# A change to a kernel

A Trainium2 kernel in raw Bass for eight cores. Each change is traced through the code before it is run; then its result is given, and at the end why.

## The inputs

The reference program's inputs, by name, type and shape, before any split over the cores:

~~~text
x: float32 [8, 128, 256]
ctx_2048: float32 [8, 128, 256]
mask_BxS2_bk0: bool [8, 128]
L0_xattn_W_qkv: float32 [768, 256]
L0_xattn_W_o: float32 [256, 256]
L0_xattn_beta_q: float32 []
L0_xattn_beta_k: float32 []
L0_xattn_gate: float32 []
L0_xattn_log_tau: float32 []
L0_ffn_gate_w: float32 [256, 8]
L0_ffn_w1: float32 [8, 256, 128]
L0_ffn_b1: float32 [8, 128]
L0_ffn_w2: float32 [8, 128, 256]
L0_ffn_b2: float32 [8, 256]
L0_ffn_shared_w1: float32 [256, 256]
L0_ffn_shared_b1: float32 [256]
L0_ffn_shared_w2: float32 [256, 256]
L0_ffn_shared_b2: float32 [256]
L1_xattn_Wq: float32 [256, 256]
L1_xattn_Wk: float32 [256, 256]
L1_xattn_Wv: float32 [256, 256]
L1_ffn_gate_w: float32 [8, 256]
L1_ffn_w1: float32 [8, 256, 176]
L1_ffn_w3: float32 [8, 256, 176]
L1_ffn_w2: float32 [8, 176, 256]
L1_ffn_sw1: float32 [256, 352]
L1_ffn_sw3: float32 [256, 352]
L1_ffn_sw2: float32 [352, 256]
L2_ffn_router_w: float32 [64, 256]
L2_ffn_gate_up_proj: float32 [64, 128, 256]
L2_ffn_down_proj: float32 [64, 256, 64]
L2_ffn_shared_gate_w: float32 [64, 256]
L2_ffn_shared_up_w: float32 [64, 256]
L2_ffn_shared_down_w: float32 [256, 64]
L2_ffn_shared_expert_gate_w: float32 [1, 256]
L3_xattn_Wh: float32 [2, 128, 128]
L3_xattn_wg_w: float32 [256, 256]
L3_xattn_wo_w: float32 [256, 256]
L3_xattn_gn_gamma: float32 [256]
L3_xattn_gn_beta: float32 [256]
L3_ffn_w_gate: float32 [256, 8]
L3_ffn_w_gate_up: float32 [8, 256, 256]
L3_ffn_w_down: float32 [8, 128, 256]
L3_ffn_w_sh_gate_up: float32 [256, 1024]
L3_ffn_w_sh_down: float32 [512, 256]
~~~

## The kernel

This version passes the check below. Parts that the changes do not touch are left out, as marked.

~~~python
from contextlib import ExitStack
import concourse.bass as bass
from concourse import mybir
F32 = mybir.dt.float32
F32R = mybir.dt.float32r
U8 = mybir.dt.uint8
ALU = mybir.AluOpType
ACT = mybir.ActivationFunctionType
AX = mybir.AxisListType
P = 128
D = 256
K = D // P
CORES = 8
B = 8
SQ = P // B
T = B * P
LN_EPS = 1e-5
RMS_EPS = 1e-6
GN_EPS = 1e-3
HEADS1 = 32
HD1 = D // HEADS1
G4 = 4 * HD1
GROUPS1 = D // G4
PAIR = 2 * SQ
STEP = 3 * SQ
HALF = HEADS1 // K
ROWS = P // 2
QUART = HALF // 2
TASKS = [(0, 1, True), (1, 1, True), (2, 1, True), (4, 1, False), (3, 1, True), (5, 1, False), (6, 2, False)]
TASK_BANKS = [0, 1, 0, 4, 1, 0, 1]
SORT_TASKS, GAP_TASK, END_TASK = [0, 1, 2], 3, 4
TASKS_AFTER = [[5], [6]]
TURNS_AFTER = [[], [0], [1], [2], [3]]
CENTRED_FIRST = 5
SUMS_AFTER = {0: (0, 3), 2: (3, 6), 3: (6, 8)}
CLIP = 54
NEG = -3.0e38
class Ffn:
    def __init__(self, experts, unit, shared, gate_rows, top, up, act, widths, shared_last=False):
        self.experts, self.gate_rows, self.top, self.up, self.act = experts, gate_rows, top, up, act
        rows = [(unit, e) for e in range(experts)]
        rows = rows + [(shared, experts)] if shared_last else [(shared, None)] + rows
        edges = [sum(u for u, _ in rows[:i]) for i in range(len(rows) + 1)]
        self.groups, at = [], 0
        for width in widths:
            cut = [(max(a, at), min(b, at + width), e) for a, b, (_, e) in zip(edges, edges[1:], rows)]
            self.groups.append(Group(up, at, width, [(a - at, b - a, e) for a, b, e in cut if b > a]))
            at += width
        assert at == edges[-1]
class Group:
    def __init__(self, up, first, width, segments):
        self.up, self.first, self.width, self.segments = up, first, width, segments
        self.chunks = [(a, min(P, width - a)) for a in range(0, width, P)]
        self.down_at = up * K * width
        self.down_cols = len(self.chunks) * D
        self.cols = self.down_at + self.down_cols
FFN = [
    Ffn(8, 128, 256, 8, 2, 1, ACT.Gelu, [256, 512, 384, 128]),
    Ffn(8, 176, 352, 8, 2, 2, ACT.Silu, [352, 512, 512, 256, 128]),
    Ffn(64, 64, 64, 65, 8, 2, ACT.Silu, [512] * 7 + [384, 192], shared_last=True),
    Ffn(8, 128, 512, 8, 2, 2, ACT.Silu, [512, 512, 384, 128]),
]
GROUPS = [g for f in FFN for g in f.groups]
BASE = [sum(len(f.groups) for f in FFN[:n]) for n in range(len(FFN) + 1)]
MAXW = 512
DOWNW = max(g.down_cols for g in GROUPS)
SPLIT0 = BASE[1]
POOL_SPLIT = [BASE[1], BASE[1] + 1, BASE[1] + 2]
UP_SEMS, DOWN_SLOTS = 8, 4
WARM_START = 6
WARM_SUM = [0, 0]
WARM_TURN = [0, 0, 5, 0, 1, 1, 3, 1]
WARM_TURNED = [1, 1, 1, 1, 1, 0, 1, 1]
WARM_QUERIES, WARM_GROUP_NORM = 1, 2
WH_AT = 3 * K * D
WHT_AT = WH_AT + K * P
GATE_AT = []
# ... lines 78 to 81 left out
REST_W = _at
F0_HIDDEN = sum(g.width for g in FFN[0].groups)
EARLY = 2 * K * D + 2 * K * D + F0_HIDDEN + 5 * B * HEADS1
RING, HIGHS = 12800, 8192
EARLY_AT = RING - EARLY
KF_AT = HIGHS - K * T - B * D
def places(sizes, room):
    spans, at = [], 0
    for n in sizes:
        at = 0 if at + n > room else at
        spans.append((at, at + n))
        at += n
    over = [max([j for j in range(i) if spans[j][0] < b and spans[j][1] > a], default=None) for i, (a, b) in enumerate(spans)]
    return spans, over
RING_SPANS, RING_OVER = places([g.down_at for g in GROUPS], RING)
HIGH_SPANS, HIGH_OVER = places([g.down_at for g in GROUPS[SPLIT0:]], HIGHS)
LATER_LOADS = sorted([(RING_OVER[g], 0, g) for g in range(11, len(GROUPS))] + [(g - DOWN_SLOTS + 2, 1, g) for g in range(8, len(GROUPS))])
SPLIT_BLOCKS = [2 * n + 1 for n in range(1, len(FFN))]
def program(nc, x_in, ident_in, coef_in, attn0_in, ctx_t, ctx_n, kv_in, rest_in, mask_in, b1_in, b2_in,
            gamma_in, beta_in, decay_in, headmask_in, w_in, out):
    with ExitStack() as ctx:
        def sb(name, shape, dt=F32):
            return ctx.enter_context(nc.sbuf_tensor(name, shape, dt))
        def sem(name):
            return ctx.enter_context(nc.semaphore(name))
# ... lines 107 to 112 left out
        ident = sb("ident", [P, P])
        spare = sb("spare", [P, P])
        early = ExitStack()
        def sb_early(name, shape):
            return early.enter_context(nc.sbuf_tensor(name, shape, F32))
# ... lines 118 to 123 left out
        with nc.sbuf_tensor("up_ring", [P, RING], F32) as up_ring:
# ... lines 125 to 127 left out
        turned_keys.enter_context(nc.sbuf_tensor("highs_only", [P, KF_AT], F32))
        kf = turned_keys.enter_context(nc.sbuf_tensor("kf", [P, B, D], F32))
        kt = turned_keys.enter_context(nc.sbuf_tensor("kt", [P, K, T], F32))
# ... lines 131 to 134 left out
        cn = sb("cn", [P, B, D + 1])
        rest_w = sb("rest_w", [P, REST_W])
        g3 = sb("g3", [P, 2, P])
        down_ring = sb("down_ring", [P, DOWN_SLOTS, DOWNW])
        b2 = sb("b2", [FFN[0].experts + 1, D])
        gb = sb("gb", [P, 2 * D])
        gam, bet = gb[:, 0:D], gb[:, D:2 * D]
        gb_row = sb("gb_row", [1, 2 * D])
        ones_r = sb("ones_r", [1, P], F32R)
        dec = sb("dec", [P, 2 * SQ])
        masku, maskf, maskb = sb("masku", [P, P], U8), sb("maskf", [P, P]), sb("maskb", [P, P])
        valid = sb("valid", [P, 1])
        rstd_s = sb("rstd_s", [P, 1])
        headmask = sb("headmask", [P, HALF + SQ])
        rowmask = sb("rowmask", [P, QUART])
        cvec, cwork = sb("cvec", [P, 4]), sb("cwork", [P, 8])
        qt = sb("qt", [P, K, P])
        qd = sb("qd", [P, K, B * STEP])
        ed = sb("ed", [P, B * STEP])
        sc, work, ex, ep = (sb(n, [P, P]) for n in ("sc", "work", "ex", "ep"))
        top, negm, esum, rsum = sb("top", [P, 56]), sb("negm", [P, 1]), sb("esum", [P, 1]), sb("rsum", [P, 1])
        avt = sb("avt", [P, K, P])
        with nc.sbuf_tensor("ksq", [P, B, D], F32) as ksq:
            pass
        v3 = sb("v3", [P, B, D])
        with nc.sbuf_tensor("wo_c", [P, K, D + 1], F32) as wo_c, nc.sbuf_tensor("shifted", [P, D + 1], F32) as shifted, \
                nc.sbuf_tensor("wbet_t", [P, K, P], F32) as wbet_t:
            pass
        vo = sb("vo", [P, B, GROUPS1, 2 * G4])
        qsq, qn = sb("qsq", [P, D]), sb("qn", [P, D])
        qss, q_y, q_a, q_b, q_h = (sb(n, [P, HEADS1]) for n in ("qss", "q_y", "q_a", "q_b", "q_h"))
        minus_means, wo_means = sb("minus_means", [P, B]), sb("wo_means", [P, K])
        rms_eps, unused = sb("rms_eps", [P, 1]), sb("unused", [P, 1])
        with nc.sbuf_tensor("b1_row", [1, F0_HIDDEN], F32) as b1_row:
            pass
        rr = sb("rr", [P, K, 2, 4, P])
        with nc.sbuf_tensor("avn", [P, D], F32) as avn:
            pass
        y1, r1 = sb("y1", [P, D]), sb("r1", [P, HEADS1])
        with nc.sbuf_tensor("b1_h", [1, F0_HIDDEN], F32R) as b1_h, nc.sbuf_tensor("b1_l", [1, F0_HIDDEN], F32R) as b1_l:
            pass
        phase1 = ExitStack()
        e1 = phase1.enter_context(nc.sbuf_tensor("e1", [P, 4, 512], F32))
        qx = phase1.enter_context(nc.sbuf_tensor("qx", [P, K, B // 2, QUART, 2 * SQ], F32))
# ... lines 179 to 182 left out
        a_own = sb("a_own", [P, 2 * P])
        a1, at = sb("a1", [P, 2 * SQ]), sb("at", [P, 2 * SQ])
        lg, le, gates, m8 = sb("lg", [P, 65]), sb("le", [P, 65]), sb("gates", [P, 65]), sb("m8", [P, 8])
        nlm, gsum, grec, gone = (sb(n, [P, 1]) for n in ("nlm", "gsum", "grec", "gone"))
        gt = sb("gt", [FFN[0].experts + 1, P])
        ps = ctx.enter_context(nc.psum_tensor("ps", [P, 8, 512], F32))
        ld_wo = sem("ld_wo")
        ld_ct, ld_kv = [sem(f"ld_ct{k}") for k in range(K)], [sem(f"ld_kv{k}") for k in range(K)]
        ld_x, ld_ident, ld_a0, ld_cn, ld_rest, ld_gates, ld_b1, ld_b2, ld_coef, ld_gb = (sem(n) for n in (
            "ld_x", "ld_ident", "ld_a0", "ld_cn", "ld_rest", "ld_gates", "ld_b1", "ld_b2", "ld_coef", "ld_gb"))
        ld_dec, ld_mask, ld_headmask = sem("ld_dec"), sem("ld_mask"), sem("ld_headmask")
        b1_hi, b1_lo, b1_ps, b1_ready, gb_ps, gb_ready = (sem(n) for n in (
            "b1_hi", "b1_lo", "b1_ps", "b1_ready", "gb_ps", "gb_ready"))
        up_loaded = [sem(f"up_loaded{s}") for s in range(UP_SEMS)]
        down_loaded = [sem(f"down_loaded{s}") for s in range(DOWN_SLOTS)]
        stored = sem("stored")
        const_ready, dve_step = sem("const_ready"), sem("dve_step")
        mv_ready, rstd_ready, xn_ready, x_added = (sem(n) for n in ("mv_ready", "rstd_ready", "xn_ready", "x_added"))
        spare_ready, ones_ready = sem("spare_ready"), sem("ones_ready")
        coef_exp, g3_ps, g3_ready = sem("coef_exp"), sem("g3_ps"), sem("g3_ready")
        xt_ps, xt_ready = [sem("xt_ps0"), sem("xt_ps1")], [sem("xt_ready0"), sem("xt_ready1")]
        qd_ready = [sem("qd_ready0"), sem("qd_ready1")]
        q_ps, z3_ps = [sem("q_ps0"), sem("q_ps1")], [sem("z3_ps0"), sem("z3_ps1")]
        sc_ps = sem("sc_ps")
        negm_ready, ex_ready, ep_ready, ept_ps, ed_ready = (sem(n) for n in (
            "negm_ready", "ex_ready", "ep_ready", "ept_ps", "ed_ready"))
        v3_ps, v3_ready, diag_zero = sem("v3_ps"), sem("v3_ready"), sem("diag_zero")
        kss_ready, key_roots, xth_ps = sem("kss_ready"), sem("key_roots"), sem("xth_ps")
        qss_ready, qrs_ready = sem("qss_ready"), sem("qrs_ready")
        avn_ready, avt_ps = sem("avn_ready"), sem("avt_ps")
        av_ps, y_ps = sem("av_ps"), sem("y_ps")
# ... lines 214 to 232 left out
        def rest(n, k):
            return rest_w[:, (n * K + k) * D:(n * K + k + 1) * D]
        w_out = rest_w[:, 2 * K * D:3 * K * D].rearrange("p (k d) -> p k d", k=K)
        def router(n, k):
            a = GATE_AT[n] + k * FFN[n].gate_rows
            return rest_w[:, a:a + FFN[n].gate_rows]
        def weights(g, a, b):
            first = RING_SPANS[g][0]
            return up_ring[:, first + a:first + b]
        def low_halves(g, a, b):
            first = RING_SPANS[g][0]
            return low_ring[:, first + a:first + b]
        def highs(g, a, b):
            first = HIGH_SPANS[g - SPLIT0][0]
            return high_ring[:, first + a:first + b]
        def halves_of(g):
            n = GROUPS[g].down_at
            return (0, n // 2), (n // 2, n)
        def loaded(g):
            return up_loaded[g % UP_SEMS], 16 * (g // UP_SEMS + 1)
        def lows(g):
            return len([i for i in range(SPLIT0, g + 1) if i not in POOL_SPLIT])
        def pool_lows(g):
            return len([i for i in range(SPLIT0, g + 1) if i in POOL_SPLIT])
        def row_spans(group):
            full = sum(P for _, size in group.chunks if size == P)
            spans = [(group.width - full, slice(full, full + P))] if full < group.width else []
            return spans + ([(P, slice(0, full))] if full else [])
        def xt_count(block):
            return block + 1 if block < 4 else block
        def keys(b):
            return slice(b * P, (b + 1) * P)
        def batches(j):
            b, n, _ = TASKS[j]
            return slice(b, b + n)
        def tasks_for(first, end):
            return max(j for j, (b, n, _) in enumerate(TASKS) if b < end and b + n > first) + 1
        def with_values(j):
            return len([t for t in TASKS[:j + 1] if t[2]])
        def own(windows):
            if len(windows.shape) == 3:
                return windows.rearrange("p k (b t) -> p k b t", t=STEP)[:, :, :, 0:SQ]
            return windows.rearrange("p (b t) -> p b t", t=STEP)[:, :, 0:SQ]
        def window(b):
            a = b * STEP - b % 2 * SQ
            return slice(a, a + PAIR)
        def pair(b):
            return slice(b // 2 * PAIR, (b // 2 + 1) * PAIR)
        UNITS = [(c, w) for c in range(K) for w in range(B // 2)]
        def mixed(c, r):
            return (rr[:, c, r, :, :].rearrange("p h (b t) -> p h b t", t=SQ),
                    ps[:, 4 + 2 * c + r, :].rearrange("p (b h t) -> p h b t", b=B, h=4))
        LAST_UNIT = len(UNITS) - 1
        def unit_heads(u):
            return [slice(0, QUART), slice(QUART, HALF)] if u == LAST_UNIT else [slice(0, HALF)]
        def score_banks(u):
            return 2 * (u % 2)
        def mixes(c, r):
            return 4 * c + 4 + (r if c == K - 1 else 0)
        B1_BANKS = [(0, slice(1024, F0_HIDDEN)), (1, slice(0, 512)), (4, slice(512, 1024))]
        GATE_BANK, UP_BANK, HT_BANK, Y_BANK, X_BANK = 0, 2, 4, 6, 7
        Q_BANKS, AV_BANKS, Z_BANKS = [2, 5], [5, 3], [0, 3]
        TOKEN_BANKS = [UP_BANK, X_BANK]
        HEAD_BANKS, TURN_BANKS, OUT_BANK = [2, 5], [5, 3], 1
# ... lines 297 to 299 left out
        def _(sp):
            sp.dma_start(x[:, :], x_in).then_inc(ld_x, 16)
            sp.dma_start(ident[:, :], ident_in).then_inc(ld_ident, 16)
            sp.dma_start(attn0_w[:, 0, :, :].rearrange("p k d -> p (k d)"), attn0_in[:, 0:K * D]).then_inc(ld_a0, 16)
            for k in range(K):
                sp.dma_start(ct[:, k, :], ctx_t[k * P:(k + 1) * P, :]).then_inc(ld_ct[k], 16)
            for k in range(K):
                sp.dma_start(kv_w[:, k, :], kv_in[:, k * 2 * D:(k + 1) * 2 * D]).then_inc(ld_kv[k], 16)
            sp.dma_start(cn[:, :, 0:D], ctx_n.rearrange("b p d -> p b d")).then_inc(ld_cn, 16)
            sp.dma_start(attn0_w[:, 1, :, :].rearrange("p k d -> p (k d)"), attn0_in[:, K * D:2 * K * D]).then_inc(ld_wo, 16)
            sp.dma_start(rest_w[:, GATE_AT[0]:], rest_in[:, GATE_AT[0]:]).then_inc(ld_gates, 16)
            KV_AT = EARLY_AT + 2 * K * D + F0_HIDDEN
            def load_up(g):
                n, (a, b) = GROUPS[g].down_at, RING_SPANS[g]
                if RING_OVER[g] is not None:
                    sp.wait_ge(up_ps, RING_OVER[g] + 1)
                if b > EARLY_AT:
                    sp.wait_ge(y_ps, 1)
                if b > EARLY_AT + 2 * K * D:
                    sp.wait_ge(z_ready, SPLIT0)
                if b > KV_AT:
                    sp.wait_ge(vals_ps, 2)
                if b > KV_AT + 2 * K * D:
                    sp.wait_ge(sk_ready, 2 * len(UNITS) if b > RING - B * HEADS1 else 1)
                sp.dma_start(weights(g, 0, n), w_in[g][:, 0:n]).then_inc(loaded(g)[0], 16)
            def load_down(g):
                a, n, last = GROUPS[g].down_at, GROUPS[g].down_cols, g - DOWN_SLOTS
                if last >= 0:
                    sp.wait_ge(dn_ps, last + 1)
                sp.dma_start(down_ring[:, g % DOWN_SLOTS, 0:n], w_in[g][:, a:a + n]).then_inc(down_loaded[g % DOWN_SLOTS], 16)
            load_up(0)
            load_up(1)
            load_down(0)
            sp.dma_start(b2[:, :], b2_in).then_inc(ld_b2, 16)
            load_up(2)
            load_down(1)
            load_up(3)
            load_down(2)
            load_up(4)
            sp.dma_start(rest_w[:, 0:GATE_AT[0]], rest_in[:, 0:GATE_AT[0]]).then_inc(ld_rest, 16)
            sp.dma_start(headmask[:, :], headmask_in).then_inc(ld_headmask, 16)
            load_down(3)
            load_up(5)
            sp.dma_start(masku[:, :], mask_in).then_inc(ld_mask, 16)
            sp.dma_start(dec[:, :], decay_in).then_inc(ld_dec, 16)
            sp.dma_start(gb_row[:, 0:D], gamma_in.rearrange("(o c) -> o c", o=1)).then_inc(ld_gb, 16)
            sp.dma_start(gb_row[:, D:2 * D], beta_in.rearrange("(o c) -> o c", o=1)).then_inc(ld_gb, 16)
            load_up(6)
            load_up(7)
            load_down(4)
            load_down(5)
            load_up(8)
            load_down(6)
            load_down(7)
            load_up(10)
            load_up(9)
            for _, second, g in LATER_LOADS:
                if second:
                    load_down(g)
                else:
                    load_up(g)
            sp.wait_ge(x_added, 4)
            sp.dma_start(out, x[:, :]).then_inc(stored, 16)
            sp.wait_ge(stored, 16)
        @block_.gpsimd
        def _(pool):
            pool.memset(mhalf[:, :], -0.5).then_inc(const_ready, 1)
            pool.memset(rms_eps[:, :], RMS_EPS).then_inc(const_ready, 1)
            pool.wait_ge(const_ready, 2)
            pool.memset(qd[:, :, :], 0.0).then_inc(diag_zero, 1)
            def power(block):
                pool.wait_ge(mv_ready, block + 1)
                pool.tensor_tensor(rstd[:, :], var_eps[:, :], mhalf[:, :], ALU.pow).then_inc(rstd_ready, 1)
            def key_squares(j):
                pool.wait_ge(kf_ready, j + 1)
                pool.tensor_tensor(ksq[:, batches(j), :], kf[:, batches(j), :], kf[:, batches(j), :], ALU.mult).then_inc(ksq_ready, 1)
            power(0)
            pool.memset(ed[:, :], 0.0).then_inc(diag_zero, 1)
            pool.memset(vo[:, :, :, G4:2 * G4], 1.0).then_inc(const_ready, 1)
            for j in SORT_TASKS:
                key_squares(j)
            power(1)
            for j in range(len(SORT_TASKS), len(TASKS)):
                key_squares(j)
            def low_up(g):
                for p, (a, b) in enumerate(halves_of(g)):
                    pool.wait_ge(wup_hi, 2 * (g - SPLIT0) + 1 + p)
                    last = pool.tensor_tensor(low_halves(g, a, b), weights(g, a, b), highs(g, a, b).bitcast(F32), ALU.subtract)
                last.then_inc(wup_rest, 1)
            power(2)
            pool.wait_ge(kt_ps, B // 2)
            pool.wait_ge(qn_ready, 1)
            for g in POOL_SPLIT:
                low_up(g)
            for block in (3, 4, 5, 6):
                power(block)
            pool.wait_ge(gn_ready, 1)
            pool.tensor_tensor(rstd[:, :], var_eps[:, :], mhalf[:, :], ALU.pow).then_inc(gnr_ready, 1)
            power(7)
        @block_.tensor
        def _(pe):
            def stay_busy(steps, bank=X_BANK):
                for _ in range(steps):
                    pe.matmul(ps[:, bank, 0:P], spare[:, :], spare[:, :], start=True, stop=True)
            def turn(block):
                stay_busy(WARM_TURN[block], bank=UP_BANK + 1 if block == 2 else X_BANK)
                for k in range(K):
                    half = xn[:, k * P:(k + 1) * P]
                    pe.wait_ge(xn_ready, 2 * block + k + 1)
                    pe.transpose(ps[:, TOKEN_BANKS[k], 0:P], half, ident[:, :]).then_inc(xt_ps[k], 1)
                    if block in SPLIT_BLOCKS:
                        last = pe.transpose(ps[:, HT_BANK, k * P:(k + 1) * P], half, ident[:, :])
                if block in SPLIT_BLOCKS:
                    last.then_inc(xth_ps, 1)
                stay_busy(WARM_TURNED[block], bank=HT_BANK + 1 if block == 3 else UP_BANK + 1)
            def tokens(block, k):
                pe.wait_ge(xt_ready[k], xt_count(block))
                return xt[:, k, :]
            def project(dst, w, source):
                for k in range(K):
                    last = pe.matmul(dst, source(k), w(k), start=k == 0, stop=k == K - 1)
                return last
            def own_products(dst, weights, moving, steps, ready=()):
                for k in range(steps):
                    if k:
                        for signal in ready:
                            pe.wait_ge(*signal)
                    for i in range(2):
                        for b in range(i, B, 2):
                            last = pe.matmul(dst(pair(b)), weights(k, window(b)), moving(k, b),
                                             start=i == 0 and k == 0, stop=i == 1 and k == steps - 1)
                return last
            def own_keys(bank, ready=()):
                return own_products(lambda rows: ps[rows, bank, 0:P], lambda k, c: qd[:, k, c],
                                    lambda k, b: ct[:, k, keys(b)], K, ready)
            def own_context(bank, width):
                return own_products(lambda rows: ps[rows, bank, 0:width], lambda _, c: ed[:, c], lambda _, b: cn[:, b, 0:width], 1)
            def residual(block):
                if block:
                    pe.wait_ge(x_added, block)
                else:
                    pe.wait_ge(ld_x, 16)
                pe.matmul(ps[:, Y_BANK, 0:D], ident[:, :], x[:, :], start=True, stop=False)
            def centred_residual(block, width):
                pe.wait_ge(xn_ready, 2 * block + 2)
                pe.matmul(ps[:, Y_BANK, 0:width], ident[:, :], xn[:, 0:width], start=True, stop=False)
            def keys_values(j, steps=range(K)):
                b, n, values = TASKS[j]
# ... lines 448 to 463 left out
            def key_turns(w):
                pe.wait_ge(kf_ready, tasks_for(2 * w, 2 * w + 2))
                if w == 0:
                    pe.wait_ge(gt_ready, 1)
                else:
                    pe.wait_ge(kt_ready, w)
                for k in range(K):
                    for t in range(2):
                        last = pe.transpose(ps[:, X_BANK, (2 * k + t) * P:(2 * k + t + 1) * P],
                                            kf[:, 2 * w + t, k * P:(k + 1) * P], ident[:, :])
                last.then_inc(kt_ps, 1)
            def bias_rows():
                pe.wait_ge(ones_ready, 1)
                for halves, row in ((b1_hi, b1_h), (b1_lo, b1_l)):
                    for i, (bank, c) in enumerate(B1_BANKS):
                        pe.wait_ge(halves, i + 1)
                        last = pe.matmul(ps[:, bank, 0:c.stop - c.start], ones_r[:, :], row[:, c], start=row is b1_h, stop=row is b1_l)
                        if row is b1_l:
                            last.then_inc(b1_ps, 1)
            def attend0():
                pe.wait_ge(spare_ready, 1)
                stay_busy(WARM_START)
                pe.wait_ge(ld_ident, 16)
                turn(0)
                bias_rows()
                pe.wait_ge(ld_a0, 16)
                for e in range(K):
                    for k in range(K):
                        last = pe.matmul(ps[:, Q_BANKS[e], 0:P], attn0_w[:, 0, k, e * P:(e + 1) * P], tokens(0, k),
                                         start=k == 0, stop=k == K - 1)
                    last.then_inc(q_ps[e], 1)
                pe.wait_ge(ld_ct[0], 16)
                pe.wait_ge(qd_ready[0], 1)
                own_keys(3, ready=[(ld_ct[1], 16), (qd_ready[1], 1)]).then_inc(sc_ps, 1)
                for j in SORT_TASKS:
                    keys_values(j)
                pe.wait_ge(ep_ready, 1)
                pe.transpose(ps[:, 5, 0:P], ep[:, :], ident[:, :]).then_inc(ept_ps, 1)
                keys_values(GAP_TASK, steps=[0])
                pe.wait_ge(ld_cn, 16)
                pe.wait_ge(ed_ready, 1)
# ... lines 505 to 511 left out
                for k in range(K):
                    pe.wait_ge(av_ready[k], 1)
                    last = pe.matmul(ps[:, Y_BANK, 0:D], avt[:, k, :], attn0_w[:, 1, k, :], start=False, stop=k == K - 1)
                last.then_inc(y_ps, 1)
                keys_values(END_TASK)
# ... lines 517 to 540 left out
            def hidden_turn(g):
                pe.wait_ge(h_ready, g + 1)
                if g >= 2:
                    pe.wait_ge(ht_ready, g - 1)
                for a, size in GROUPS[g].chunks:
                    last = pe.transpose(ps[0:size, HT_BANK + g % 2, a:a + P], hid[:, g % 2, a:a + size], ident[:, :])
                last.then_inc(ht_ps, 1)
            def down(g, first, last_group):
                group, slot = GROUPS[g], g % DOWN_SLOTS
                pe.wait_ge(ht_ready, g + 1)
                pe.wait_ge(down_loaded[slot], 16 * (g // DOWN_SLOTS + 1))
                for c, (a, size) in enumerate(group.chunks):
                    last = pe.matmul(ps[:, Y_BANK, 0:D], ht[0:size, g % 2, a:a + P], down_ring[0:size, slot, c * D:(c + 1) * D],
                                     start=first and c == 0, stop=last_group and c == len(group.chunks) - 1)
                last.then_inc(dn_ps, 1)
            def experts(n):
# ... lines 557 to 571 left out
                for i in range(count + 2):
# ... lines 573 to 584 left out
                    if n == 0 and i == 1:
                        pe.wait_ge(ld_b2, 16)
                        pe.wait_ge(gt_ready, 1)
                        pe.matmul(ps[:, Y_BANK, 0:D], gt[:, :], b2[:, :], start=False, stop=False)
                    if n == 0 and i < len(TURNS_AFTER):
                        for w in TURNS_AFTER[i]:
# ... lines 591 to 593 left out
            def values3(b):
                for h in range(2):
                    at_ = (b % 2) * D + h * P
                    last = pe.matmul(ps[:, V3_BANKS[b // 2], at_:at_ + P], ct[:, h, keys(b)],
                                     rest_w[:, WH_AT + h * P:WH_AT + (h + 1) * P], start=True, stop=True)
                if b % 2:
                    last.then_inc(v3_ps, 1)
            def attend1():
# ... lines 602 to 605 left out
                def values(b):
                    last = project(ps[:, 4 + (b - B // 2) // 2, b % 2 * D:(b % 2 + 1) * D], lambda k: kv_w[:, k, D:2 * D],
                                   lambda k: ct[:, k, keys(b)])
                    if b % 2:
                        last.then_inc(vals_ps, 1)
# ... lines 611 to 614 left out
                for k in range(K):
                    last = pe.transpose(ps[:, Y_BANK, k * P:(k + 1) * P], qn[:, k * P:(k + 1) * P], ident[:, :])
                last.then_inc(qnt_ps, 1)
                values(B - 1)
                def scores(u):
                    c, w = UNITS[u]
                    pe.wait_ge(kt_ready, w + 1)
                    pe.wait_ge(qx_ready, u + 1)
                    if u >= 2:
                        pe.wait_ge(sk_ready, 2 * (u - 1))
                    for t in range(2):
                        for r in range(2):
                            rows = slice(r * ROWS, (r + 1) * ROWS)
                            last = pe.matmul(ps[:, score_banks(u) + r, t * QUART * SQ:(t + 1) * QUART * SQ], kt[rows, c, keys(2 * w + t)],
                                             qx[rows, c, w, :, t * SQ:(t + 1) * SQ], start=True, stop=True)
                    last.then_inc(s1_ps, 1)
                def mix(u):
# ... lines 632 to 636 left out
                    for r in range(2):
                        if r < len(unit_heads(u)):
                            pe.wait_ge(e1_ready, u + r + 1)
                        for t in range(2):
                            b = 2 * w + t
                            for s in range(2):
                                a = t * HALF * SQ + (2 * r + s) * 4 * SQ
                                last = pe.matmul(ps[2 * G4 * s:2 * G4 * (s + 1), 4 + 2 * c + r, b * 4 * SQ:(b + 1) * 4 * SQ],
                                                 vo[:, b, 4 * c + 2 * r + s, :], e1[:, u % 4, a:a + 4 * SQ],
                                                 start=True, stop=True)
                        if r + 1 == 2 or u == LAST_UNIT:
                            last.then_inc(o1_ps, 1)
                def output_turn(c, r):
                    pe.wait_ge(mixed_out[r], c + 1)
                    for h in range(4):
                        last = pe.transpose(ps[:, 4 + 2 * c + r, h * P:(h + 1) * P], rr[:, c, r, h, :], ident[:, :])
                    last.then_inc(rrt_ps, 1)
# ... lines 654 to 665 left out
            def attend2():
                pe.wait_ge(ld_gb, 32)
                pe.matmul(ps[:, 0, :], spare[0:1, :], gb_row[:, :], start=True, stop=True).then_inc(gb_ps, 1)
                turn(4)
                pe.wait_ge(qd_ready[0], 2)
# ... lines 671 to 678 left out
                pe.wait_ge(centred, B)
                own_context(Y_BANK, D + 1).then_inc(y_ps, 1)
            def retain():
                for h in range(2):
                    wt = rest_w[:, WHT_AT + h * P:WHT_AT + (h + 1) * P]
                    last = pe.matmul(ps[:, 5, h * P:(h + 1) * P], wt, wt, start=True, stop=True)
                last.then_inc(g3_ps, 1)
                turn(6)
                pe.wait_ge(g3_ready, 1)
                for h in range(2):
                    pe.matmul(ps[:, Z_BANKS[h], 0:P], g3[:, h, :], tokens(6, h), start=True, stop=True).then_inc(z3_ps[h], 1)
                pe.matmul(ps[:, 1, 0:D], xt[:, 0, :], rest(1, 0), start=True, stop=False)
                for h in range(2):
                    pe.wait_ge(qd_ready[h], 3)
                    own_products(lambda rows: ps[rows, HEAD_BANKS[h], 0:P], lambda _, c: qd[:, h, c],
                                 lambda _, b: ct[:, h, keys(b)], 1).then_inc(a_ps, 1)
                pe.matmul(ps[:, 1, 0:D], xt[:, 1, :], rest(1, 1), start=False, stop=True).then_inc(wg_ps, 1)
                for h in range(2):
                    if h == 0:
                        pe.wait_ge(ld_headmask, 16)
                    pe.wait_ge(a_ready, h + 1)
                    last = pe.matmul(ps[:, 3, h * SQ:(h + 1) * SQ], a_own[:, h * P:(h + 1) * P], headmask[:, HALF:HALF + SQ],
                                     start=True, stop=True)
                last.then_inc(at_ps, 1)
                pe.wait_ge(offset_ready, 2)
# ... lines 704 to 717 left out
                for k in range(K):
                    last = pe.matmul(ps[:, Y_BANK, 0:D + 1], wbet_t[:, k, :], wo_c[:, k, :], start=False, stop=k == K - 1)
                last.then_inc(shift_ps, 1)
                for k in range(K):
# ... lines 722 to 736 left out
        def _(act):
            def copy(dst, src):
                return act.activation(dst, src, ACT.Copy)
            def keys_values(j):
                b, n, values = TASKS[j]
                act.wait_ge(kv_ps, j + 1)
                copy(kf[:, batches(j), :].rearrange("p b d -> p (b d)"), ps[:, TASK_BANKS[j], 0:n * D]).then_inc(kf_ready, 1)
                if j == 0:
                    act.wait_ge(const_ready, 3)
                if values:
                    copy(vo[:, b, :, 0:G4], ps[:, TASK_BANKS[j], D:2 * D].rearrange("p (g e) -> p g e", e=G4)).then_inc(vo_ready, 1)
            def key_copy(w):
                act.wait_ge(kt_ps, w + 1)
                copy(kt[:, :, 2 * w * P:2 * (w + 1) * P],
                     ps[:, X_BANK, :].rearrange("p (k t) -> p k t", k=K)).then_inc(kt_ready, 1)
            def mixed_copy(c, r):
                act.wait_ge(o1_ps, mixes(c, r))
                copy(*mixed(c, r)).then_inc(mixed_out[r], 1)
            def x_copy(block):
                act.wait_ge(xn_ready, 2 * (block + 1))
                copy(x[:, :], ps[:, Y_BANK, 0:D]).then_inc(x_added, 1)
            def table(function):
                act.activation(unused[:, :], rms_eps[:, :], function)
            def centre(rows):
                act.wait_ge(av_ps, 1)
                act.wait_ge(means_ready, 1)
                for b in range(rows.start, rows.stop):
                    act.activation(cn[:, b, 0:D], cn[:, b, 0:D], ACT.Identity, bias=minus_means[:, b:b + 1]).then_inc(centred, 1)
            def weights_out(n):
                act.wait_ge(ept_ps, n)
                if n == 1:
                    act.wait_ge(diag_zero, 2)
                copy(own(ed[:, :]), ps[:, 5, 0:P].rearrange("p (b t) -> p b t", t=SQ)).then_inc(ed_ready, 1)
            def high_up(g, parts=(0, 1)):
                act.wait_ge(*loaded(g))
                if HIGH_OVER[g - SPLIT0] is not None:
                    act.wait_ge(up_ps, SPLIT0 + HIGH_OVER[g - SPLIT0] + 1)
                elif HIGH_SPANS[g - SPLIT0][1] > KF_AT:
                    act.wait_ge(kt_ps, B // 2)
                    act.wait_ge(ksq_ready, len(TASKS))
                for a, b in [halves_of(g)[p] for p in parts]:
                    copy(highs(g, a, b), weights(g, a, b)).then_inc(wup_hi, 1)
            def values3(w):
                act.wait_ge(v3_ps, w + 1)
                copy(v3[:, 2 * w:2 * w + 2, :], ps[:, V3_BANKS[w], :].rearrange("p (b d) -> p b d", b=2)).then_inc(v3_ready, 1)
# ... lines 782 to 826 left out
                        group = GROUPS[g]
                        act.wait_ge(ht_ps, g + 1)
                        if g >= 2:
                            act.wait_ge(dn_ps, g - 1)
                        for rows, c in row_spans(group):
                            last = copy(ht[0:rows, g % 2, c], ps[0:rows, HT_BANK + g % 2, c])
                        last.then_inc(ht_ready, 1)
                    if n and i < count - 1 and g0 + i + 4 < len(GROUPS):
                        high_up(g0 + i + 4)
                if n and g0 + count + 3 < len(GROUPS):
                    high_up(g0 + count + 3)
            def first_groups(n):
                high_up(BASE[n])
                high_up(BASE[n] + 1)
            act.dma_start(b1_row[:, :], b1_in.rearrange("(o c) -> o c", o=1)).then_inc(ld_b1, 16)
            act.dma_start(cvec[:, :], coef_in.rearrange("(o c) -> o c", o=1).broadcast_to([P, 4])).then_inc(ld_coef, 16)
            act.wait_ge(ld_b1, 16)
            for _, c in B1_BANKS:
                copy(b1_h[:, c], b1_row[:, c]).then_inc(b1_hi, 1)
            for i, (bank, c) in enumerate(B1_BANKS):
                act.wait_ge(b1_ps, i + 1)
                copy(b1[:, c], ps[:, bank, 0:c.stop - c.start]).then_inc(b1_ready, 1)
            act.wait_ge(ld_coef, 16)
            act.activation(cwork[:, 0:1], cvec[:, 2:3], ACT.Exp, scale=-1.0)
            act.activation(cwork[:, 1:2], cvec[:, 3:4], ACT.Exp).then_inc(coef_exp, 1)
            act.wait_ge(negm_ready, 1)
            act.activation(ex[:, :], sc[:, :], ACT.Exp, bias=negm[:, :]).then_inc(ex_ready, 1)
            act.wait_ge(const_ready, 2)
            table(ACT.Gelu)
            for j in SORT_TASKS[:-1]:
                keys_values(j)
            weights_out(1)
            keys_values(SORT_TASKS[-1])
            act.wait_ge(avt_ps, 1)
            copy(avt[:, 0, :], ps[:, AV_BANKS[0], 0:P]).then_inc(av_ready[0], 1)
            centre(slice(0, CENTRED_FIRST))
            x_copy(1)
            keys_values(GAP_TASK)
            keys_values(END_TASK)
            experts(0)
            def values(i):
                b = B // 2 + 2 * i
                act.wait_ge(vals_ps, i + 1)
                copy(vo[:, b:b + 2, :, 0:G4].rearrange("p b g e -> p (b g) e"),
                     ps[:, 4 + i, :].rearrange("p (g e) -> p g e", e=G4)).then_inc(vo_ready, 1)
# ... lines 872 to 916 left out
            act.wait_ge(shift_ps, 1)
            copy(shifted[:, :], ps[:, Y_BANK, 0:D + 1]).then_inc(shift_ready, 1)
            experts(3)
        @block_.vector
        def _(dve):
            steps = [0]
            def step(instruction):
                instruction.then_inc(dve_step, 1)
                steps[0] += 1
                return steps[0]
            def after(instruction):
                dve.wait_ge(dve_step, step(instruction))
            def moments(src):
                after(dve.bn_stats(stat[:, 0:6], src))
                after(dve.bn_aggr(mv[:, :], stat[:, 0:6]))
            def norm(block):
                done = {1: (y_ps, 1), 2: (dn_ps, BASE[1]), 4: (dn_ps, BASE[2]), 6: (dn_ps, BASE[3])}
                src = x[:, :]
                if block in done:
                    dve.wait_ge(*done[block])
                    src = ps[:, Y_BANK, 0:D]
                elif block:
                    dve.wait_ge(x_added, block)
# ... lines 940 to 948 left out
            def diagonal(banks, done, count):
                for k in range(K):
                    dve.wait_ge(done[k], count)
                    dve.tensor_copy(own(qd[:, k, :]), ps[:, banks[k], 0:P].rearrange("p (b t) -> p b t", t=SQ)).then_inc(
                        qd_ready[k], 1)
            def turned(block):
                for k in range(K):
                    dve.wait_ge(xt_ps[k], block + 1)
                    dve.tensor_copy(xt[:, k, :], ps[:, TOKEN_BANKS[k], 0:P]).then_inc(xt_ready[k], 1)
            def key_squares(first, end):
                dve.wait_ge(ksq_ready, tasks_for(first, end))
                dve.tensor_reduce(kss[:, first * HEADS1:end * HEADS1], ksq[:, first:end, :].rearrange("p b (n d) -> p (b n) d", d=HD1),
                                  AX.X, ALU.add).then_inc(kss_ready, 1)
            def attend0():
                norm(0)
                turned(0)
                for i, (_, c) in enumerate(B1_BANKS):
                    dve.wait_ge(b1_hi, i + 1)
                    dve.tensor_tensor(b1_l[:, c], b1_row[:, c], b1_h[:, c].bitcast(F32), ALU.subtract).then_inc(b1_lo, 1)
                dve.wait_ge(diag_zero, 1)
                diagonal(Q_BANKS, q_ps, 1)
                dve.wait_ge(coef_exp, 1)
                after(dve.tensor_scalar(cwork[:, 2:3], cwork[:, 0:1], 1.0, None, ALU.add))
                step(dve.reciprocal(cwork[:, 3:4], cwork[:, 2:3]))
                after(dve.tensor_tensor(cwork[:, 4:5], cvec[:, 0:1], cvec[:, 1:2], ALU.subtract))
                after(dve.scalar_tensor_tensor(cwork[:, 5:6], cwork[:, 4:5], cwork[:, 3:4], cvec[:, 1:2], ALU.mult, ALU.add))
                after(dve.tensor_scalar(cwork[:, 7:8], cwork[:, 5:6], cwork[:, 1:2], D ** -0.5, ALU.mult, ALU.mult))
                dve.wait_ge(rstd_ready, 1)
                dve.wait_ge(sc_ps, 1)
                after(dve.tensor_scalar(sc[:, :], ps[:, 3, 0:P], cwork[:, 7:8], rstd[:, :], ALU.mult, ALU.mult))
                after(dve.max(top[:, 0:8], sc[:, :]))
                dve.tensor_scalar(negm[:, :], top[:, 0:1], -1.0, None, ALU.mult).then_inc(negm_ready, 1)
                for r in range(1, (CLIP + 7) // 8):
                    after(dve.match_replace(work[:, :], top[:, 8 * r - 8:8 * r], (sc if r == 1 else work)[:, :], NEG))
                    after(dve.max(top[:, 8 * r:8 * r + 8], work[:, :]))
                dve.wait_ge(ex_ready, 1)
                dve.scalar_tensor_tensor(ep[:, :], sc[:, :], top[:, CLIP - 1:CLIP], ex[:, :], ALU.is_ge, ALU.mult).then_inc(ep_ready, 1)
# ... lines 986 to 1035 left out
            def hidden(n, g):
# ... lines 1037 to 1042 left out
                if group.up == 2 and len(group.segments) > 1 and all(n_ == size for _, n_, _ in group.segments):
# ... lines 1044 to 1046 left out
                    v = ps[:, UP_BANK + g % 2, 0:group.width]
                    step(dve.tensor_tensor(wide(v), wide(v), some.unsqueeze(2).broadcast_to([P, len(group.segments), size]), ALU.mult))
                    dve.wait_ge(s_ready, g + 1)
                    dve.wait_ge(dve_step, steps[0])
# ... lines 1051 to 1065 left out
            def low_up(g, parts=(0, 1)):
                for p in parts:
                    dve.wait_ge(wup_hi, 2 * (g - SPLIT0) + 1 + p)
                    a, b = halves_of(g)[p]
                    last = dve.tensor_tensor(low_halves(g, a, b), weights(g, a, b), highs(g, a, b).bitcast(F32), ALU.subtract)
                if parts[-1] == 1:
                    last.then_inc(wup_lo, 1)
            def experts(n):
# ... lines 1074 to 1126 left out
                if n == 3:
                    dve.wait_ge(dn_ps, g0 + count)
                    dve.scalar_tensor_tensor(x[:, :], ps[:, Y_BANK, 0:D], offset, xn[:, 0:D], ALU.add, ALU.add).then_inc(x_added, 1)
            def attend1():
                norm(2)
# ... lines 1132 to 1144 left out
                dve.scalar_tensor_tensor(qn[:, :].rearrange("p (n d) -> p n d", d=HD1),
                                         ps[:, 2, 0:D].rearrange("p (n d) -> p n d", d=HD1), rstd[:, :],
                                         q_y[:, :].unsqueeze(2).broadcast_to([P, HEADS1, HD1]), ALU.mult, ALU.mult).then_inc(qn_ready, 1)
                dve.wait_ge(qnt_ps, 1)
                def queries(u):
                    c, w = UNITS[u]
                    a = c * P + 2 * w * SQ
                    dve.tensor_tensor(qx[:, c, w, :, :], ps[:, Y_BANK, a:a + 2 * SQ].unsqueeze(1).broadcast_to([P, QUART, 2 * SQ]),
                                      rowmask[:, :].unsqueeze(2).broadcast_to([P, QUART, 2 * SQ]), ALU.mult).then_inc(qx_ready, 1)
                def scaled(u):
                    c, w = UNITS[u]
# ... lines 1156 to 1161 left out
                    for r in range(2):
                        heads = slice(r * QUART, (r + 1) * QUART)
                        dve.tensor_tensor(dst[:, :, heads, :],
                                          ps[:, score_banks(u) + r, 0:2 * QUART * SQ].rearrange("p (b n t) -> p b n t", b=2, t=SQ),
                                          norms[:, :, heads].unsqueeze(3).broadcast_to([P, 2, QUART, SQ]),
                                          ALU.mult).then_inc(sk_ready, 1)
                def mixed_copy(c, r):
                    dve.wait_ge(o1_ps, mixes(c, r))
                    dve.tensor_copy(*mixed(c, r)).then_inc(mixed_out[r], 1)
# ... lines 1171 to 1182 left out
                    def heads(r, s):
                        parts = ps[:, 4 + 2 * c + r, s * G4:]
                        return bass.AP(tensor=parts.tensor, offset=parts.offset,
                                       ap=[list(parts.ap[0]), [2 * G4, 2], [P + HD1, 4], [1, HD1]])
                    def recips(r):
                        return r1[:, 16 * c + 8 * r:16 * c + 8 * r + 8].rearrange("p (g h) -> p g h", h=4)
# ... lines 1189 to 1201 left out
            def attend2():
# ... lines 1203 to 1208 left out
                after(dve.scalar_tensor_tensor(sc[:, :], ps[:, 4, 0:P], rstd_s[:, :], maskb[:, :], ALU.mult, ALU.add))
                dve.tensor_reduce(negm[:, :], sc[:, :], AX.X, ALU.max, negate=True).then_inc(negm_ready, 1)
                low_up(BASE[2] + 2, parts=[1])
                dve.wait_ge(ex_ready, 2)
# ... lines 1213 to 1216 left out
                for c in (slice(0, P), slice(P, D + 1)):
                    dve.scalar_tensor_tensor(xn[:, c], ps[:, Y_BANK, c], rsum[:, :], xn[:, c], ALU.mult, ALU.add).then_inc(xn_ready, 1)
            def retain():
                norm(6)
# ... lines 1221 to 1224 left out
                after(dve.tensor_scalar(wo_c[:, :, D], wo_means[:, :], 1.0 / D, None, ALU.mult))
                dve.tensor_tensor(wo_c[:, :, 0:D], w_out, wo_c[:, :, D].unsqueeze(2).broadcast_to([P, K, D]), ALU.subtract).then_inc(wo_ready, 1)
                dve.wait_ge(at_ps, 1)
                dve.wait_ge(ld_dec, 16)
# ... lines 1229 to 1248 left out
                for c in (slice(0, P), slice(P, D + 1)):
                    dve.scalar_tensor_tensor(xn[:, c], ps[:, OUT_BANK, c], rstd[:, :], shifted[:, c], ALU.mult, ALU.add).then_inc(xn_ready, 1)
            dve.memset(spare[:, :], 1.0).then_inc(spare_ready, 1)
            dve.wait_ge(spare_ready, 1)
            dve.tensor_copy(ones_r[:, :], spare[0:1, :]).then_inc(ones_ready, 1)
            dve.wait_ge(ld_x, 16)
            attend0()
# ... lines 1256 to 1262 left out
def halves(m):
    import numpy as np
    return np.concatenate([m[k * P:(k + 1) * P] for k in range(K)], axis=1)
def pack(firsts, second):
    import numpy as np
    width = second.shape[0]
    rows = -(-width // P) * P
    second = np.concatenate([second, np.zeros((rows - width, D), np.float32)], axis=0)
    return np.concatenate([halves(m) for m in firsts] + [second[r:r + P] for r in range(0, rows, P)], axis=1)
def decay_table():
    import numpy as np
    gam = 1.0 - 2.0 ** (-5.0 - np.arange(2, dtype=np.float64))
    s, t = np.arange(P)[:, None], np.arange(P)[None, :]
    d = np.where(t <= s, gam[:, None, None] ** (t - s), 0.0)
    d = d / np.sqrt(d.sum(axis=-1))[:, None, :] / np.sqrt(float(P))
    return np.ascontiguousarray(d.transpose(1, 0, 2).astype(np.float32))
def kernel(**inputs):
# ... lines 1280 to 1284 left out
    def units(w):
        return w.transpose(1, 0, 2).reshape(w.shape[1], -1)
# ... lines 1287 to 1325 left out
        own = slice(c * SQ, (c + 1) * SQ)
# ... lines 1327 to 1329 left out
    ap = {k: nc.dram_tensor(k, v.shape, mybir.dt.from_np(v.dtype), kind="ExternalInput").ap() for k, v in maps[0].items()}
    ws = [ap.pop(f"w{n}_in") for n in range(len(w))]
    out = nc.dram_tensor("y_out", (P, D), F32, kind="ExternalOutput").ap()
# ... lines 1333 to 1336 left out
~~~

## The check

Each version is built for the chip and then run in the instruction-level simulator with its race detector on. The run must end, and the outputs must be finite and agree with the reference within bounds. A version can fail by a data race, a semaphore race, a deadlock, NaN or inf, wrong values, a read of memory that it has not written, or a refusal by the build. The simulator fills memory that was never written with NaN and refuses most reads of bytes that still belong to an earlier tile.

## Change 1, to the kernel above

~~~diff
--- before.py
+++ after.py
@@ -147,7 +147,8 @@
         rstd_s = sb("rstd_s", [P, 1])
         headmask = sb("headmask", [P, HALF + SQ])
         rowmask = sb("rowmask", [P, QUART])
-        cvec, cwork = sb("cvec", [P, 4]), sb("cwork", [P, 8])
+        cvec, cvec_row, cwork = sb("cvec", [P, 4]), sb("cvec_row", [1, 4]), sb("cwork", [P, 8])
+        first_words = sb("first_words", [16, 6])
         qt = sb("qt", [P, K, P])
         qd = sb("qd", [P, K, B * STEP])
         ed = sb("ed", [P, B * STEP])
@@ -195,7 +196,7 @@
             "b1_hi", "b1_lo", "b1_ps", "b1_ready", "gb_ps", "gb_ready"))
         up_loaded = [sem(f"up_loaded{s}") for s in range(UP_SEMS)]
         down_loaded = [sem(f"down_loaded{s}") for s in range(DOWN_SLOTS)]
-        stored = sem("stored")
+        stored, ld_first, coef_ps, coef_ready = sem("stored"), sem("ld_first"), sem("coef_ps"), sem("coef_ready")
         const_ready, dve_step = sem("const_ready"), sem("dve_step")
         mv_ready, rstd_ready, xn_ready, x_added = (sem(n) for n in ("mv_ready", "rstd_ready", "xn_ready", "x_added"))
         spare_ready, ones_ready = sem("spare_ready"), sem("ones_ready")
@@ -486,6 +487,8 @@
                 pe.wait_ge(ld_ident, 16)
                 turn(0)
                 bias_rows()
+                pe.wait_ge(ld_coef, 16)
+                pe.matmul(ps[:, Y_BANK, 0:4], spare[0:1, :], cvec_row[:, :], start=True, stop=True).then_inc(coef_ps, 1)
                 pe.wait_ge(ld_a0, 16)
                 for e in range(K):
                     for k in range(K):
@@ -839,14 +842,17 @@
                 high_up(BASE[n])
                 high_up(BASE[n] + 1)
             act.dma_start(b1_row[:, :], b1_in.rearrange("(o c) -> o c", o=1)).then_inc(ld_b1, 16)
-            act.dma_start(cvec[:, :], coef_in.rearrange("(o c) -> o c", o=1).broadcast_to([P, 4])).then_inc(ld_coef, 16)
+            act.dma_start(cvec_row[:, :], coef_in.rearrange("(o c) -> o c", o=1)).then_inc(ld_coef, 16)
+            act.dma_start(first_words[:, 0:2], attn0_in[0:P:8, 0:2]).then_inc(ld_first, 16)
+            act.dma_start(first_words[:, 2:4], ctx_t[0:D:16, 0:2]).then_inc(ld_first, 16)
+            act.dma_start(first_words[:, 4:6], kv_in[0:P:8, 0:2]).then_inc(ld_first, 16)
             act.wait_ge(ld_b1, 16)
             for _, c in B1_BANKS:
                 copy(b1_h[:, c], b1_row[:, c]).then_inc(b1_hi, 1)
             for i, (bank, c) in enumerate(B1_BANKS):
                 act.wait_ge(b1_ps, i + 1)
                 copy(b1[:, c], ps[:, bank, 0:c.stop - c.start]).then_inc(b1_ready, 1)
-            act.wait_ge(ld_coef, 16)
+            act.wait_ge(coef_ready, 1)
             act.activation(cwork[:, 0:1], cvec[:, 2:3], ACT.Exp, scale=-1.0)
             act.activation(cwork[:, 1:2], cvec[:, 3:4], ACT.Exp).then_inc(coef_exp, 1)
             act.wait_ge(negm_ready, 1)
@@ -965,8 +971,11 @@
                 for i, (_, c) in enumerate(B1_BANKS):
                     dve.wait_ge(b1_hi, i + 1)
                     dve.tensor_tensor(b1_l[:, c], b1_row[:, c], b1_h[:, c].bitcast(F32), ALU.subtract).then_inc(b1_lo, 1)
+                dve.wait_ge(coef_ps, 1)
+                dve.tensor_copy(cvec[:, :], ps[:, Y_BANK, 0:4]).then_inc(coef_ready, 1)
                 dve.wait_ge(diag_zero, 1)
                 diagonal(Q_BANKS, q_ps, 1)
+                dve.wait_ge(coef_ready, 1)
                 dve.wait_ge(coef_exp, 1)
                 after(dve.tensor_scalar(cwork[:, 2:3], cwork[:, 0:1], 1.0, None, ALU.add))
                 step(dve.reciprocal(cwork[:, 3:4], cwork[:, 2:3]))
~~~

### Trace

1. Hunks in order.
 - Tensors: adds `cvec_row` [1, 4] (16 bytes a partition) and `first_words` [16, 6] (24 bytes).
 - Semaphores: adds `ld_first`, `coef_ps`, `coef_ready`.
 - PE, `attend0`: after `bias_rows()`, a wait on `ld_coef` and a matmul of `spare[0:1, :]` by `cvec_row` into `ps[:, Y_BANK, 0:4]`, bank 6.
 - ACT: the broadcast load of `cvec` becomes a one-row load of `cvec_row`; three loads into `first_words` follow, each with 16 on `ld_first`.
 - ACT: the wait before the two `Exp` instructions is now `coef_ready` 1 instead of `ld_coef` 16.
 - DVE, `attend0`: after the `b1_l` loop, a wait on `coef_ps` and a copy of bank 6 columns 0:4 to `cvec`; after `diagonal`, a wait on `coef_ready`.

2. Space and aliasing. The growth is 40 bytes a partition before padding, and several allocations (lines 107 to 134 and 179 to 182) are left out, so the total cannot be formed. The overlaid pairs, such as `ksq` with `v3` and `b1_row` with `rr`, are opened after `cwork`. Both new tensors are kept for the whole program, so a later overlay starts at the same shifted place as the tensor over it. The rings and `kf`/`kt` are allocated earlier and do not move. Relative overlaps stay as they were.

3. Who writes the matmul's operands? `spare` is set by `dve.memset(spare[:, :], 1.0).then_inc(spare_ready, 1)`, and PE opens with `pe.wait_ge(spare_ready, 1)`. `cvec_row` is written only by the ACT-queue load with 16 on `ld_coef`; PE waits for the full 16, which the Trainium skill gives as the point at which all data has landed. One DMA uses that semaphore, so no other increment can fill the count.

4. Legality and value of that matmul. The stationary operand is 1 partition by 128 columns, the moving one 1 partition by 4 columns, both F32, both starting at partition 0. The output is 128 partitions by 4 fp32 columns, 16 bytes in one bank. The same form stands in `attend2`: `spare[0:1, :]` by `gb_row`, also F32. Contraction over one row gives 1.0 times each coefficient on every partition, which is what the old broadcast load put in `cvec`. `start=True, stop=True` makes it a single-matmul group that overwrites, so stale bits do not matter.

5. Is bank 6 free before it? Printed PE work up to that point: `stay_busy` in bank 7; `turn(0)` in `TOKEN_BANKS` 2 and 7, then the filler in bank 3; `bias_rows` in 0, 1 and 4. Bank 6 has no earlier user and no open accumulation group.

6. Can a later PE write to bank 6 meet DVE's copy? The Q products use 2 and 5, `own_keys` uses 3, and the sort tasks use 0, 1 and 0. The final accumulation into `Y_BANK` is `start=False`, so its opener, perhaps `residual(0)`, is in the left-out lines 505 to 511 or another unprinted place; it is not visible. The printed lines before that gap include `pe.wait_ge(ep_ready, 1)`. On DVE the producer of `ep` comes after `dve.wait_ge(coef_ready, 1)`, and `coef_ready` is incremented by the copy itself on completion. Hence PE past `ep_ready` is ordered behind the read of bank 6. For an opener in the gap, that chain closes the question of a bank conflict or a lost value.

7. Data flow into `cvec`. DVE writes it after `coef_ps` 1, which sits on the matmul. ACT reads `cvec[:, 2:3]` and `cvec[:, 3:4]` after `coef_ready` 1. DVE reads `cvec[:, 0:1]` and `cvec[:, 1:2]` in `tensor_tensor` and `scalar_tensor_tensor`. Program order alone would be weak: the skill's Vector page says the DRAIN does not make a same-engine read-after-write safe. The added `dve.wait_ge(coef_ready, 1)` closes exactly that. `coef_ready` has one increment, so neither waiter can be satisfied by another source. The copy reads fp32 from PSUM and writes fp32 to SBUF, 4 columns on each side, which VectorE allows.

8. Is there a cycle? ACT issues its loads, waits `ld_b1`, makes three `b1_h` pieces, then waits `b1_ps` 1, 2, 3.
 - DVE makes `b1_lo` 1, 2, 3 from `b1_hi`, then stops at `coef_ps`.
 - PE in `bias_rows` needs `b1_hi` 1 to 3 and `b1_lo` 1 to 3; all have been incremented before DVE stops. It raises `b1_ps` to 3, then needs `ld_coef` 16, a load already issued. The matmul fires `coef_ps`.
 - DVE copies, then `diagonal` needs `q_ps`. PE reaches those products after the matmul, with `xt_ready` already incremented by `turned(0)`.
 - ACT gets `coef_ready`, does the two `Exp`s, and raises `coef_exp` 1, for which DVE waits after `diagonal`.
 - Pool's `diag_zero` 1 comes from a memset waiting only on its own `const_ready`.
 No wait depends on a later step of its own producer.

9. The three `first_words` loads. Rows `0:P:8` are 0, 8, ..., 120, 16 rows; `0:D:16` of `ctx_t` is 0, 16, ..., 240, also 16; `kv_in[0:P:8]` is 16. Each destination is [16, 2], and columns 0:2, 2:4 and 4:6 are disjoint. Sources are inputs, which nothing writes. The `ctx_t` rows reach 240, inside the 256 that `ct` loads; `attn0_in` and `kv_in` are used as 128-row inputs. The inner run is 8 contiguous bytes; each row is one short run, far under the descriptor limit.

10. Does the shared semaphore of those loads race? `ld_first` climbs to 48, and no printed line waits on it. With no waiter, no count can be met by the wrong increment. Nothing printed reads `first_words` either, so neither late data nor unwritten bytes can reach an output. What remains is their end: nothing explicitly waits for them, although SP's final `stored` wait comes long after. The skill does not say how unfinished loads at the end are treated; this leaves some residual risk, as does the stepped slice of a DRAM operand at build.

11. Remaining uses of the replaced signal: `ld_coef` now has PE as its printed waiter. `cwork` order is unaltered, since `coef_exp` still follows the second `Exp`. Any use of `cvec` in left-out lines is not visible; `cvec` is filled once, in `attend0`.

12. Weighing. No certain fault was found. The riskiest new access is DVE's read of bank 6 and its handover to `cvec`; `coef_ps` before it, `coef_ready` after it and `ep_ready` on PE close it. The unwaited `first_words` loads are the leftover doubt. The forecast is that the version passes.

Verdict before the run: it passes the check (chance of passing: 84 in 100).

### Result

The version failed with a semaphore race.

~~~text
SemaphoreRace: The program ends on core 0 but no engine of the core is ordered after these semaphore increments. Wait for each on core 0 before the program ends (a plain Pool drain also waits for Pool's own DMAs):
  semaphore $137 ld_first: Activation (I-1233) (incremented it to 16), Activation (I-1234) (incremented it to 32), Activation (I-1235) (incremented it to 48)
~~~

## Trying a fix

Step 10 already found these unwaited loads: the three `first_words` loads are I-1233, I-1234 and I-1235, raising `ld_first` to 16, 32 and 48. SP's `stored` wait counts another semaphore and orders none of them. A final `sp.wait_ge(ld_first, 48)` covers all three.

~~~diff
--- before.py
+++ after.py
@@ -363,4 +363,5 @@
             sp.dma_start(out, x[:, :]).then_inc(stored, 16)
             sp.wait_ge(stored, 16)
+            sp.wait_ge(ld_first, 48)
         @block_.gpsimd
         def _(pool):
~~~

The three loads add 16 each, so 48 is the full total and SP is ordered after every increment, whatever their completion order. ACT issues them before its first wait, so the new wait cannot deadlock. It adds no memory and no semaphore. `coef_ps` and `coef_ready` already have waiters. The remaining risk is a value fault or another fault that this report hid; the trace of bank 6 makes that unlikely. Chance of passing: 95 in 100.

The patched version passed the check.

The run confirms that one wait on SP for the full count gives every load of `first_words` an end before the program's; it does not test the patched version on a chip. The patch cures the fault and keeps the whole change. It gives up only SP's freedom to end before those loads. The same wait on ACT, after its last printed work, is another place.

## Why change 1 failed

The rule comes from the message: some engine of the core must be ordered after each DMA's increment before the program ends. A DMA's count is full only when its data has landed, not at issue, and the Trainium skill's DMA page says completion is not FIFO per issuing engine. Before the change, ACT's two loads had waits on `ld_b1` and `ld_coef`. What an unwaited load would do on a chip was not run.

The trace in hindsight. Step 10 saw the missing wait and did not judge it a fault. It tested only for a wait met by the wrong increment: "With no waiter, no count can be met by the wrong increment." The check's semaphore race also covers a DMA's increment that no engine is ordered after at the end.

The step did ask about the end, but leaned on "SP's final `stored` wait comes long after". Being late is not an order. The printed tail of SP gave the hint: even the output store, which nothing in the kernel reads back, is followed by `sp.wait_ge(stored, 16)`. Step 12 then named the right leftover doubt, but its forecast that the version passes was false, and the verdict still gave 84.

Step 8's conclusion, "No wait depends on a later step of its own producer", serves for deadlock but leaves increments without waits unexamined. The patched version bears out the count of 48 in step 10.

To carry over. When a raw Bass change adds a DMA's semaphore increment, find an engine of the core that is ordered after it before the program ends, even if nothing reads the data. That is usually a wait for the full count; a wait on an unrelated semaphore does not order it, however late it comes.
